# A change to a kernel

A Trainium2 kernel in Tile for eight cores. Each change is traced through the code before it is run; then its result is given, and at the end why.

## The inputs

From the reference program:

~~~python
kernel_name = 'mk_cond_seq_d2_seqx_r2_52c14e'
~~~

The reference program's inputs, by name, type and shape, before any split over the cores:

~~~text
x: bfloat16 [8, 512, 512]
cond_1024: bfloat16 [8, 512]
L0_cond_g1: bfloat16 [512]
L0_cond_w_ada1: bfloat16 [1024, 512]
L0_cond_b_ada1: bfloat16 [1024]
L0_cond_w_qkv: bfloat16 [1536, 512]
L0_cond_b_qkv: bfloat16 [1536]
L0_cond_w_proj: bfloat16 [512, 512]
L0_cond_b_proj: bfloat16 [512]
L0_cond_g2: bfloat16 [512]
L0_cond_w_ada2: bfloat16 [1024, 512]
L0_cond_b_ada2: bfloat16 [1024]
L0_cond_w_fc1: bfloat16 [2048, 512]
L0_cond_b_fc1: bfloat16 [2048]
L0_cond_w_fc2: bfloat16 [512, 2048]
L0_cond_b_fc2: bfloat16 [512]
L1_cond_norm1_w: bfloat16 [512]
L1_cond_film1_w: bfloat16 [512, 1024]
L1_cond_film1_b: bfloat16 [1024]
L1_cond_q_w: bfloat16 [512, 512]
L1_cond_q_b: bfloat16 [512]
L1_cond_k_w: bfloat16 [512, 512]
L1_cond_k_b: bfloat16 [512]
L1_cond_v_w: bfloat16 [512, 512]
L1_cond_v_b: bfloat16 [512]
L1_cond_proj_w: bfloat16 [512, 512]
L1_cond_proj_b: bfloat16 [512]
L1_cond_norm2_w: bfloat16 [512]
L1_cond_film2_w: bfloat16 [512, 1024]
L1_cond_film2_b: bfloat16 [1024]
L1_cond_mlp_w1: bfloat16 [512, 2048]
L1_cond_mlp_b1: bfloat16 [2048]
L1_cond_mlp_w2: bfloat16 [2048, 512]
L1_cond_mlp_b2: bfloat16 [512]
~~~

## The kernel

This version passes the check below. Parts that the changes do not touch are left out, as marked.

~~~python
from contextlib import ExitStack
from concourse import mybir
import concourse.bass as bass
from concourse.libnrt import PhysicalAddress, get_dma_mask_from_physical, logical_to_physical_core_id
from concourse.kernels.custom_comms.operand import DstId, remote_transfer
AF = mybir.ActivationFunctionType
ALU = mybir.AluOpType
AX = mybir.AxisListType
BF = mybir.dt.bfloat16
F16 = mybir.dt.float16
F32 = mybir.dt.float32
I16 = mybir.dt.int16
ALL8 = ("core_a", "core_b", "hbm")
AB = ("core_a", "core_b")
GROUPS = [list(range(8))]
def input_shard_spec():
    return {
        "x": (ALL8, None, None),
        "L0_cond_w_ada1": (ALL8, None),
        "L0_cond_b_ada1": (ALL8,),
        "L0_cond_w_ada2": (ALL8, None),
        "L0_cond_b_ada2": (ALL8,),
# ... lines 23 to 36 left out
def kernel(tc, ins, outs):
    nc = tc.nc
    out = outs[0]
    V, S, G, T = nc.vector, nc.scalar, nc.gpsimd, nc.tensor
    ET = mybir.EngineType
    L0 = lambda n: ins["L0_cond_" + n]
    L1 = lambda n: ins["L1_cond_" + n]
    with ExitStack() as es:
# ... lines 45 to 50 left out
        gp = es.enter_context(tc.psum_pool(name="gp", bufs=2))
        att = ExitStack()
        ap_ = att.enter_context(tc.psum_pool(name="ap", bufs=2))
        op_ = att.enter_context(tc.psum_pool(name="op", bufs=1))
# ... lines 55 to 58 left out
        def gps(dt=F32, n=512):
            return gp.tile([128, n], dt, name="g", tag="g")
        def load(eng, pool, shape, nm, ap):
            t = pool.tile(shape, BF, name=nm)
            eng.dma_start(out=t[:], in_=ap)
            return t
# ... lines 65 to 72 left out
        def brow(nm, ap):
            return load(nc.sync, cp, [128, 512], nm, ap.partition_broadcast(128))
        def after(dma, inst):
            tc.add_manual_dep(dma.ins, inst.ins.name,
                              mybir.DependencyInfo(mybir.DependencyClass.Sync, mybir.DependencyReason.DATA),
                              reason="keep bulk loads behind a small exchange")
        idb = cp.tile([128, 128], BF, name="idb")
        idf = cp.tile([128, 128], F32, name="idf")
        idh = cp.tile([128, 128], F16, name="idh")
        onf = cp.tile([128, 128], F32, name="onf")
        onbb = cp.tile([128, 128], BF, name="onbb")
# ... lines 84 to 91 left out
        cnt = cp.tile([1, 6], F32, name="cnt")
        for i, n in enumerate((1024 * 512, 1536 * 512, 1024 * 512, 512 * 512, 2048 * 512, 2048 * 512)):
            V.memset(cnt[:, i:i + 1], 1.0 / n)
        mhalf = cp.tile([128, 4], F32, name="mhalf")
        V.memset(mhalf[:], -0.5)
        m1536 = cp.tile([128, 1], F32, name="m1536")
        V.memset(m1536[:], -1536.0)
        p1536 = cp.tile([128, 1], F32, name="p1536")
        V.memset(p1536[:], 1536.0)
        selz = cp.tile([128, 4, 32], BF, name="selz")
# ... lines 102 to 104 left out
        bmask = cp.tile([128, 32], BF, name="bmask")
# ... lines 106 to 108 left out
        def rstd_of(ss, n):
            ms = sp.tile([128, 4], F32, name="ms", tag="ms")
            G.tensor_scalar(out=ms[:, :n], in0=ss, scalar1=1e-6, scalar2=None, op0=ALU.add)
            rs = sp.tile([128, 4], F32, name="rstd", tag="rstd")
            G.tensor_tensor(out=rs[:, :n], in0=ms[:, :n], in1=mhalf[:, :n], op=ALU.pow)
            return rs
        def transpose4(src, dst, eng, pool=None):
            ps = (pool or gps)(BF)
            for k in range(4):
                T.transpose(ps[:, 128 * k:128 * k + 128], src[:, 128 * k:128 * k + 128], idb[:])
            v = ps[:].rearrange("p (k c) -> p k c", c=128)
            if eng is S:
                S.activation(dst, v, AF.Copy)
            else:
                V.tensor_copy(dst, v)
        x1a = cp.tile([1, 8, 2], F32, name="x1a")
        x1b = cp.tile([1, 8, 4], F32, name="x1b")
        e1r = st.tile([1, 8, 128], BF, name="e1r")
        e2r = cp.tile([1, 8, 640], BF, name="e2r")
        w1_ = wp.tile([128, 8192], BF, name="w1", tag="w1")
        qkvT = w1_[:, 0:6144].rearrange("p (r f) -> p r f", r=8)
        projT = w1_[:, 6144:8192].rearrange("p (r f) -> p r f", r=8)
        fc1T = wp.tile([128, 8, 1024], BF, name="fc1T", tag="w2")
        fc2T = wp.tile([128, 8, 1024], BF, name="fc2T", tag="w3")
        aw = wp.tile([128, 8, 520], BF, name="aw")
        xdT = rp.tile([128, 4, 512], BF, name="xdT", tag="b")
        turn = [0]
        ring = [(ap_, "sc"), (op_, "po"), (ap_, "sc"), (op_, "pz")]
        def sps(dt=F32, n=512):
            turn[0] += 1
            pool, tag = ring[turn[0] % len(ring)]
            return pool.tile([128, n], dt, name="sps", tag=tag)
# ... lines 141 to 146 left out
        with ss_:
            def share(dst, src, i, acq, **kw):
                kw = kw or dict(repeat="R p f -> S p R f")
                inc = cc.remote_dma_broadcast_einops(dst, src, remote_sem=cc.sems[i], **kw)
                cc.wait_inc(cc.sems[i], inc, acquire=[acq])
            junk = st.tile([128, 1024], BF, name="junk")
            acc = st.tile([128, 2], F32, name="acc")
            accb = st.tile([128, 4], F32, name="accb")
            def sums(a, c0, n, dst, i):
                ps = sps()
                T.matmul(ps[0:1, 0:n], onf[:, 0:1], a[:, 0:n], start=True, stop=True)
                x = st.tile([1, 4], F32, name="x1s%d" % i)
                r = V.tensor_tensor(out=x[:, 0:n], in0=ps[0:1, 0:n], in1=cnt[:, c0:c0 + n], op=ALU.mult)
                share(dst[:], x[:, 0:n], i, dst[:])
                return r
            V.tensor_reduce(out=acc[:, 0:1], in_=wa1[:], axis=AX.X, op=ALU.add, apply_absolute_value=True)
            S.activation(junk[:, 0:768], wqkv[:], AF.Abs, accum_out=acc[:, 1:2])
            cm = st.tile([8, 4], F32, name="cm")
# ... lines 165 to 168 left out
            xt = rp.tile([128, 4, 512], BF, name="xt")
# ... lines 170 to 178 left out
            wpj = s2.tile([128, 4, 256], BF, name="wpj")
# ... lines 180 to 182 left out
            stg = cp.tile([56, 128], BF, name="stg")
# ... lines 184 to 197 left out
            cqh = st.tile([8, 512], F16, name="cqh")
            cq = st.tile([8, 512], BF, name="cq")
            V.tensor_scalar(out=cqh[:], in0=cc_[:], scalar1=cm[:, 2:3], scalar2=1536.0, op0=ALU.mult, op1=ALU.add)
            V.tensor_scalar(out=cq[:], in0=cqh[:], scalar1=1536.0, scalar2=cm[:, 1:2], op0=ALU.subtract, op1=ALU.mult)
            cT = s2.tile([128, 2, 4, 8], BF, name="cT")
# ... lines 203 to 212 left out
            def scales(xr, n, nm):
                ps = sps()
                T.matmul(ps[:, 0:8 * n], onf[0:1, :], xr[:].rearrange("p r f -> p (r f)"), start=True, stop=True)
                isw = cp.tile([128, n], F32, name="isw" + nm)
                sw = cp.tile([128, n], F32, name="sw" + nm)
                V.tensor_reduce(out=isw[:], in_=ps[:, 0:8 * n].rearrange("p (r f) -> p f r", r=8), axis=AX.X,
                                op=ALU.add)
                V.tensor_scalar(out=isw[:], in0=isw[:], scalar1=1e-5, scalar2=None, op0=ALU.max)
                V.reciprocal(sw[:], isw[:])
                return isw, sw
            def tern(w, sc, n, nm, pool=st):
                y = pool.tile([128, n], F16, name="y" + nm)
                V.tensor_scalar(out=y[:], in0=w[:], scalar1=sc, scalar2=1536.0, op0=ALU.mult, op1=ALU.add)
                V.tensor_scalar(out=y[:], in0=y[:], scalar1=1537.0, scalar2=1535.0, op0=ALU.min, op1=ALU.max)
                return y
            def tpost(y, nb):
                ps = sps(F16, 1024)
                for j in range(nb):
                    T.transpose(ps[:, 128 * j:128 * j + 128], y[:, 128 * j:128 * j + 128], idh[:])
                return ps
            def tpevac(ps, nb, dst, eng):
                v = ps[:, 0:128 * nb].rearrange("p (j c) -> p j c", c=128)
                if eng is V:
                    V.tensor_scalar(out=dst, in0=v, scalar1=1536.0, scalar2=None, op0=ALU.subtract)
                else:
                    S.activation(dst, v, AF.Identity, bias=m1536[:, 0:1])
            ssx = st.tile([128, 4], F32, name="ssx")
# ... lines 240 to 242 left out
            xn = rp.tile([128, 4, 512], BF, name="xn", tag="a")
# ... lines 244 to 246 left out
            a1T = st.tile([128, 4, 128], BF, name="a1T")
# ... lines 248 to 253 left out
            e1 = st.tile([8, 128], BF, name="e1")
# ... lines 255 to 257 left out
            qkvS = st.tile([128, 768], BF, name="qkvS")
# ... lines 259 to 265 left out
            def tpb(srcs, nm):
                ps = sps(BF, 1024)
                for j, s in enumerate(srcs):
                    T.transpose(ps[:, 128 * j:128 * j + 128], s, idb[:])
                r = s2.tile([128, 128 * len(srcs)], BF, name=nm)
                S.activation(r[:], ps[:, 0:128 * len(srcs)], AF.Copy)
                return r
# ... lines 273 to 279 left out
            vec = cp.tile([128, 56], F32, name="vec")
            vqb = cp.tile([128, 8], BF, name="vqb")
            projS = st.tile([128, 256], BF, name="projS")
# ... lines 283 to 286 left out
            vrep = s2.tile([128, 4, 8], BF, name="vrep")
            V.tensor_copy(vrep[:], vqb[:, 4:8].unsqueeze(2).to_broadcast([128, 4, 8]))
            pe2 = ap_.tile([128, 1024], F32, name="pe2", tag="sc")
            paw = ap_.tile([128, 1024], F32, name="paw", tag="sc")
# ... lines 291 to 294 left out
            def modrows(er, gb, nm, pool, eng):
                ps = pool()
                T.matmul(ps[:], onb[0:1, :], er[:, 0:4, 0:128], start=True, stop=True)
                a = cp.tile([128, 512], BF, name="modA" + nm)
# ... lines 299 to 301 left out
                b = cp.tile([128, 512], BF, name="modB" + nm)
# ... lines 303 to 308 left out
            xm = [wk_.tile([128, 512], BF, name="xm", tag="xm", bufs=4) for _ in range(4)]
            mq = [sp.tile([128, 3, 2], F32, name="mq", tag="mq") for _ in range(2)]
            ym = [None] * 4
            def mul_a(t, E=V):
                E.tensor_tensor(out=xm[t][:], in0=xn[:, t], in1=A1[:], op=ALU.mult)
            def add_b(t, E=V):
                E.tensor_tensor(out=xm[t][:], in0=xm[t][:], in1=B1[:], op=ALU.add)
# ... lines 316 to 327 left out
            a2T = s2.tile([128, 4, 128], BF, name="a2T")
# ... lines 329 to 338 left out
            e2 = s2.tile([8, 640], BF, name="e2")
            e2f = s2.tile([8, 640], F32, name="e2f")
            aws = s2.tile([128, 520], BF, name="aws")
# ... lines 342 to 352 left out
            def amax(t):
                V.tensor_reduce(out=mq[t // 2][:, 0, t % 2:t % 2 + 1], in_=xm[t][:], axis=AX.X, op=ALU.max,
                                apply_absolute_value=True)
            def step(p):
                V.tensor_scalar(out=mq[p][:, 1], in0=mq[p][:, 0], scalar1=1e-5, scalar2=1.0 / 127, op0=ALU.max,
                                op1=ALU.mult)
            def inv(p):
                V.reciprocal(mq[p][:, 2], mq[p][:, 1])
            def qy(t, E):
                ym[t] = wk_.tile([128, 512], F16, name="qy", tag="qy", bufs=3)
                s_ = mq[t // 2][:, 2, t % 2:t % 2 + 1]
                if E is S:
                    S.activation(ym[t][:], xm[t][:], AF.Identity, scale=s_, bias=p1536[:, 0:1])
                else:
                    V.tensor_scalar(out=ym[t][:], in0=xm[t][:], scalar1=s_, scalar2=1536.0, op0=ALU.mult, op1=ALU.add)
            xqs = [None] * 4
            def finq(t):
                xq = xqs[t] = wk_.tile([128, 512], BF, name="xq", tag="xq", bufs=3)
                V.tensor_scalar(out=xq[:], in0=ym[t][:], scalar1=1536.0, scalar2=mq[t // 2][:, 1, t % 2:t % 2 + 1],
                                op0=ALU.subtract, op1=ALU.mult)
            def fint(t, eng):
                transpose4(xqs[t][:], xdT[:, :, 128 * t:128 * t + 128], eng)
# ... lines 375 to 391 left out
            WQ = qkvT.rearrange("p (k h) c -> p k (h c)", h=2)
            WP = projT.rearrange("p (k h) c -> p k (h c)", h=2)
            qT = rp.tile([128, 4, 512], BF, name="qT", tag="c")
            kT = rp.tile([128, 4, 512], BF, name="kT", tag="d")
            vv = rp.tile([128, 4, 512], BF, name="vv", tag="e")
            isa = lambda i: iswa[:, i:i + 1]
            isb = lambda i: iswb[:, i:i + 1]
            def proj_q(g, hf):
                tk = slice(256 * hf, 256 * hf + 256)
                ps = gps(n=256)
                for k in range(4):
                    T.matmul(ps[:], WQ[:, k, 128 * g:128 * g + 128], xdT[:, k, tk], start=(k == 0), stop=(k == 3))
                V.tensor_scalar(out=qT[:, g, tk], in0=ps[:], scalar1=isa(1), scalar2=col("bqk", g), op0=ALU.mult,
                                op1=ALU.add)
            def proj_k(g, c=slice(0, 512)):
                ps = gps(n=c.stop - c.start)
                for k in range(4):
                    T.matmul(ps[:], WQ[:, k, 512 + 128 * g:640 + 128 * g], xdT[:, k, c], start=(k == 0), stop=(k == 3))
                V.tensor_scalar(out=kT[:, g, c], in0=ps[:], scalar1=isa(1), scalar2=col("bqk", 4 + g), op0=ALU.mult,
                                op1=ALU.add)
            def proj_v(t, ps):
                for k in range(4):
                    T.matmul(ps[:], xdT[:, k, 128 * t:128 * t + 128], WQ[:, k, 1024:1536], start=(k == 0),
                             stop=(k == 3))
            def evac_v(t, ps):
                V.scalar_tensor_tensor(out=vv[:, t], in0=ps[:], scalar=isa(1), in1=bvb[:], op0=ALU.mult, op1=ALU.add)
            col = lambda nm, i: vec[:, rows[nm] + i:rows[nm] + i + 1]
            vps = [op_.tile([128, 512], F32, name="vps", tag=tg) for tg in ("po", "pz")]
# ... lines 420 to 427 left out
        def values2(t):
            ps = vps[1] if t == 1 else gps()
            proj_v(t, ps)
            evac_v(t, ps)
        yf1 = [s2.tile([128, 1024], F16, name="yf1")]
        yf2 = s2.tile([128, 1024], F16, name="yf2")
        G.tensor_scalar(out=yf1[0][:], in0=wf1[:], scalar1=swb[:, 2:3], scalar2=1536.0, op0=ALU.mult, op1=ALU.add)
        G.tensor_scalar(out=yf1[0][:], in0=yf1[0][:], scalar1=1535.0, scalar2=1537.0, op0=ALU.max, op1=ALU.min)
        def tern_fc2():
            G.tensor_scalar(out=yf2[:], in0=wf2[:], scalar1=swb[:, 3:4], scalar2=1536.0, op0=ALU.mult, op1=ALU.add)
            G.tensor_scalar(out=yf2[:], in0=yf2[:], scalar1=1535.0, scalar2=1537.0, op0=ALU.max, op1=ALU.min)
        fc1S = s2.tile([128, 1024], BF, name="fc1S")
        def share_fc1():
            ps = gps(F16, 1024)
            for j in range(8):
                T.transpose(ps[:, 128 * j:128 * j + 128], yf1[0][:, 128 * j:128 * j + 128], idh[:])
            tpevac(ps, 8, fc1S[:].rearrange("p (c j) -> p j c", j=8), V)
            share(fc1T[:], fc1S[:], 6, fc1T[:])
        def share_fc2():
            fc2S = s2.tile([128, 2, 512], BF, name="fc2S")
            ps = gps(F16, 1024)
            for j in range(8):
                T.transpose(ps[:, 128 * j:128 * j + 128], yf2[:, 128 * j:128 * j + 128], idh[:])
            tpevac(ps, 8, fc2S[:].rearrange("p k (c j) -> p j k c", j=4), V)
            share(fc2T[:], fc2S[:].rearrange("p k f -> p (k f)"), 8, fc2T[:])
        e2b = cp.tile([128, 8, 128], BF, name="e2b")
        bvp = cp.tile([128, 512], BF, name="bvp")
        A2 = cp.tile([128, 512], BF, name="modA2")
        B2 = e2b[:, 4:8].rearrange("p r c -> p (r c)")
        ucol = cp.tile([128, 4], F32, name="ucol")
        fcol = [cp.tile([128, 8], F32, name="fcol%d" % i) for i in range(2)]
        e2d = nc.dram_tensor("e2d", [8, 640], BF, kind="Internal").ap()
# ... lines 460 to 462 left out
        def second_rows():
            ps = gps()
            for i in range(2):
                for r in range(8):
                    T.matmul(ps[:, 8 * i + r:8 * i + r + 1], e2r[:, r, 128 + 128 * i:256 + 128 * i], onb[0:1, 0:1],
                             start=True, stop=True)
            yield
            for i, nm in ((0, "n1"), (1, "n2")):
                f = fcol[i]
                V.scalar_tensor_tensor(out=f[:, 0:4], in0=ps[:, 8 * i:8 * i + 4], scalar=1.0,
                                       in1=vec[:, rows[nm]:rows[nm] + 4], op0=ALU.add, op1=ALU.mult)
                V.tensor_copy(f[:, 4:8], ps[:, 8 * i + 4:8 * i + 8])
            yield
            V.scalar_tensor_tensor(out=A2[:], in0=e2b[:, 0:4].rearrange("p r c -> p (r c)"), scalar=1.0, in1=g2b[:],
                                   op0=ALU.add, op1=ALU.mult)
            V.tensor_copy(ucol[:].rearrange("p (h t) -> p h t", h=2), aw[:, 0:2, 256:258])
        late = {}
        def keep_warm(n):
            ps = gps()
            for _ in range(n):
                T.matmul(ps[:], idb[:], bvb[:], start=True, stop=True)
        oT = [rp.tile([128, 4, 256], BF, name="oT%d" % i, tag="f%d" % i) for i in range(2)]
        zs = [cp.tile([128, 256], BF, name="zs%d" % i) for i in range(2)]
        odT = rp.tile([128, 4, 512], BF, name="odT", tag="a")
        x1, x2, x3 = [None] * 4, [None] * 4, [None] * 4
        xdT2 = rp.tile([128, 4, 512], BF, name="xdT2", tag="b")
        SC0 = 32 ** -0.5
        def sumsq(xs, E=S):
            n = len(xs)
            ss = sp.tile([128, 2], F32, name="ss", tag="ss")
            for i, x in enumerate(xs):
                j = wk_.tile([128, 512], BF, name="sqj", tag="qj")
                if E is V:
                    V.scalar_tensor_tensor(out=j[:], in0=x[:], scalar=1.0 / 512, in1=x[:], op0=ALU.mult, op1=ALU.mult,
                                           accum_out=ss[:, i:i + 1])
                    continue
                S.activation(j[:], x[:], AF.Square, scale=512 ** -0.5, accum_out=ss[:, i:i + 1])
            return rstd_of(ss[:, 0:n], n)
        def quant2(xs, dsts, E=V):
            m = sp.tile([128, 3, 2], F32, name="q2", tag="q2")
            for i, x in enumerate(xs):
                V.tensor_reduce(out=m[:, 0, i:i + 1], in_=x[:], axis=AX.X, op=ALU.max, apply_absolute_value=True)
            V.tensor_scalar(out=m[:, 1], in0=m[:, 0], scalar1=1e-5, scalar2=1.0 / 127, op0=ALU.max, op1=ALU.mult)
            V.reciprocal(m[:, 2], m[:, 1])
            ys = []
            for i, x in enumerate(xs):
                y = wk_.tile([128, 512], F16, name="qy", tag="qy", bufs=3)
                if i and E is S:
                    S.activation(y[:], x[:], AF.Identity, scale=m[:, 2, i:i + 1], bias=p1536[:, 0:1])
                else:
                    V.tensor_scalar(out=y[:], in0=x[:], scalar1=m[:, 2, i:i + 1], scalar2=1536.0, op0=ALU.mult, op1=ALU.add)
                ys.append(y)
            for i, y in enumerate(ys):
                V.tensor_scalar(out=dsts[i][:], in0=y[:], scalar1=1536.0, scalar2=m[:, 1, i:i + 1], op0=ALU.subtract,
                                op1=ALU.mult)
        def attn_pair(hf, pool, E=V):
            ts = (2 * hf, 2 * hf + 1)
            tt = lambda t: slice(128 * t, 128 * t + 128)
            def t4(x):
                ps = pool(BF)
                for k in range(4):
                    T.transpose(ps[:, 128 * k:128 * k + 128], x[:, 128 * k:128 * k + 128], idb[:])
                return ps
            def evac(dst, pss, E=V):
                for t, ps in zip(ts, pss):
                    v = ps[:].rearrange("p (k c) -> p k c", c=128)
                    if E is S and t == ts[1]:
                        S.activation(dst[:, :, tt(t)], v, AF.Copy)
                    else:
                        V.tensor_copy(dst[:, :, tt(t)], v)
            pzs, xb = [], []
            for i, t in enumerate(ts):
                tk = slice(128 * i, 128 * i + 128)
                pz = pool(BF, 1024)
                T.transpose(pz[:, 512:640], zs[hf][:, tk], idb[:])
                for g in range(4):
                    T.transpose(pz[:, 128 * g:128 * g + 128], oT[hf][:, g, tk], idb[:])
                pzs.append(pz)
                x = res.tile([128, 512], F32, name="res", tag="res")
                G.tensor_tensor(out=x[:], in0=xt[:, t], in1=bpb[:], op=ALU.add)
                xb.append(x)
            yield
            rz = sp.tile([128, 2, 4, 4], F32, name="rz", tag="rz")
            ot = []
            for i in range(2):
                zv = pzs[i][:, 512:640].rearrange("p (h r) -> p r h", h=4)
                V.reciprocal(rz[:, i, :, 0:2], zv[:, 0:4, 2:4])
                V.reciprocal(rz[:, i, :, 2:4], zv[:, 0:4, 0:2])
            for i in range(2):
                o = wk_.tile([128, 512], BF, name="ot", tag="ot")
                V.tensor_tensor(out=o[:].rearrange("p (a d) -> p a d", d=32),
                                in0=pzs[i][:, 0:512].rearrange("p (a d) -> p a d", d=32),
                                in1=rz[:, i].rearrange("p g h -> p (g h)").unsqueeze(2).to_broadcast([128, 16, 32]),
                                op=ALU.mult)
                ot.append(o)
            yield
            oq = [wk_.tile([128, 512], BF, name="oq", tag="oq") for _ in ts]
            quant2(ot, oq)
            yield
            pss = [t4(oq[0])]
            yield
            pss.append(t4(oq[1]))
            yield
            evac(odT, pss)
            yield
            pss = []
            for t in ts:
                ps = pool()
                for k in range(4):
                    T.matmul(ps[:], odT[:, k, tt(t)], WP[:, k], start=(k == 0), stop=(k == 3))
                pss.append(ps)
                yield
            for i, t in enumerate(ts):
                x1[t] = res.tile([128, 512], F32, name="res", tag="res")
                V.scalar_tensor_tensor(out=x1[t][:], in0=pss[i][:], scalar=isb(1), in1=xb[i][:], op0=ALU.mult, op1=ALU.add)
            rs = sumsq([x1[t] for t in ts], S if hf else V)
            yield
            xm = [wk_.tile([128, 512], BF, name="xm", tag="xm", bufs=4) for _ in ts]
            for i, t in enumerate(ts):
                V.scalar_tensor_tensor(out=xm[i][:], in0=x1[t][:], scalar=rs[:, i:i + 1], in1=A2[:], op0=ALU.mult,
                                       op1=ALU.mult)
                G.tensor_tensor(out=x1[t][:], in0=x1[t][:], in1=bf2b[:], op=ALU.add)
            for i in range(2):
                V.tensor_tensor(out=xm[i][:], in0=xm[i][:], in1=B2, op=ALU.add)
            xq = [wk_.tile([128, 512], BF, name="xq", tag="xq", bufs=3) for _ in ts]
            quant2(xm, xq, S if hf else V)
            yield
            pss = [t4(xq[0])]
            yield
            pss.append(t4(xq[1]))
            yield
            evac(xdT2, pss, S if hf else V)
        pp = att.enter_context(tc.sbuf_pool(name="pp", bufs=4, reuse_waits="tile"))
        fb = att.enter_context(tc.sbuf_pool(name="fb", bufs=1, reuse_waits="tile"))
        units = [(hf, g, kp, pr) for hf in range(2) for g in range(4) for kp in range(2) for pr in range(2)]
        P = {}
        def scores(i):
            hf, g, kp, _ = units[2 * i]
            sc = [ap_.tile([128, 2, 2, 256], F32, name="sc", tag="sc") for _ in range(2)]
            for kt in range(2):
                k0 = 128 * (2 * kp + kt)
                for h in range(4):
                    hp = slice(32 * h, 32 * h + 32)
                    T.matmul(sc[h // 2][:, h % 2, kt], kT[hp, g, k0:k0 + 128], qT[hp, g, 256 * hf:256 * hf + 256],
                             start=True, stop=True)
            for pr in range(2):
                p = P[2 * i + pr] = pp.tile([128, 2, 2, 256], BF, name="pt", tag="pt")
                S.activation(p[:], sc[pr][:], AF.Exp, scale=SC0)
        pacc = {}
        def av(e):
            hf, g, kp, pr = units[e]
            if kp == 0 and pr == 0:
                pacc["o"] = op_.tile([128, 256], F32, name="po", tag="po")
                if g == 0:
                    pacc["z"] = op_.tile([128, 256], F32, name="pz", tag="pz")
            po, pz = pacc["o"], pacc["z"]
            for k2 in range(2):
                kt = 2 * kp + k2
                for j in range(2):
                    h = 2 * pr + j
                    T.matmul(po[32 * h:32 * h + 32, :], vv[:, kt, 128 * g + 32 * h:128 * g + 32 * h + 32], P[e][:, j, k2],
                             start=(kt == 0), stop=(kt == 3))
                for j in range(2):
                    z = 32 * ((2 * pr + j + 2) % 4)
                    T.matmul(pz[z:z + 32, :], selz[:, g], P[e][:, j, k2], start=(kt == 0 and g == 0),
                             stop=(kt == 3 and g == 3))
            if (kp, pr) == (1, 1):
                S.activation(oT[hf][:, g], po[:], AF.Copy)
                if g == 3:
                    V.tensor_copy(zs[hf][:], pz[:])
        nrm = cp.tile([128, 4], F32, name="nrm")
        def norms(src, n, i, c):
            ps = gps(n=n)
            for g in range(4):
                T.matmul(ps[32 * g:32 * g + 32, :], bmask[:], sqs[src, g][:, c], start=True, stop=True)
            V.tensor_reduce(out=nrm[:, i:i + 1], in_=ps[:], axis=AX.X, op=ALU.max)
        sqs = {}
        def square(src, g, c):
            if (src, g) not in sqs:
                sqs[src, g] = pp.tile([128, 512], BF, name="sq", tag="sq", bufs=8)
            G.tensor_tensor(out=sqs[src, g][:, c], in0=(qT, kT)[src][:, g, c], in1=(qT, kT)[src][:, g, c], op=ALU.mult)
        def guard_flag(hf):
            c = slice(256 * hf, 256 * hf + 256)
            norms(0, 256, 0, c)
            yield
            if hf == 0:
                norms(1, 512, 1, slice(0, 512))
                yield
            V.tensor_tensor(out=nrm[:, 2:3], in0=nrm[:, 0:1], in1=nrm[:, 1:2], op=ALU.mult)
            ps = gp.tile([1, 128], F32, name="g", tag="g")
            T.transpose(ps[:], nrm[:, 2:3], idf[:])
            V.tensor_reduce(out=nrm[0:1, 3:4], in_=ps[:], axis=AX.X, op=ALU.max)
            flag = cp.tile([1, 1], mybir.dt.int32, name="flag%d" % hf)
            V.tensor_scalar(out=flag[:], in0=nrm[0:1, 3:4], scalar1=64.0 * 64.0 * 32.0, scalar2=None, op0=ALU.is_gt)
            late["flag", hf] = flag
        def true_max(hf):
            fl = nc.values_load(late["flag", hf][:], min_val=0, max_val=1,
                                skip_runtime_bounds_check_because="is_gt gives 0 or 1")
            flat = lambda t: t[:].rearrange("p g c -> p (g c)")
            with tc.If(fl > 0, preferred_fallthrough_block=False):
                V.memset(zs[hf][:], 1.0)
                with tc.For_i(0, 4) as g, tc.For_i(0, 2) as t:
                    qg = fb.tile([128, 128], BF, name="qg", tag="qg")
                    V.tensor_copy(qg[:], flat(qT)[:, bass.ds(g * 512 + t * 128 + 256 * hf, 128)])
                    kg = fb.tile([128, 512], BF, name="kg", tag="kg")
                    V.tensor_copy(kg[:], flat(kT)[:, bass.ds(g * 512, 512)])
                    vg = fb.tile([128, 4, 128], BF, name="vg", tag="vg")
                    V.tensor_copy(vg[:], vv[:, :, bass.ds(g * 128, 128)])
                    og = fb.tile([128, 128], BF, name="og", tag="og")
                    for h in range(4):
                        hp = slice(32 * h, 32 * h + 32)
                        ps = gps()
                        T.matmul(ps[:], qg[hp, :], kg[hp, :], start=True, stop=True)
                        m = fb.tile([128, 4], F32, name="fm", tag="fm")
                        V.tensor_reduce(out=m[:, 0:1], in_=ps[:], axis=AX.X, op=ALU.max)
                        V.tensor_scalar(out=m[:, 1:2], in0=m[:, 0:1], scalar1=-SC0, scalar2=None, op0=ALU.mult)
                        p = fb.tile([128, 512], BF, name="fp", tag="fp")
                        S.activation(p[:], ps[:], AF.Exp, bias=m[:, 1:2], scale=SC0, accum_out=m[:, 2:3])
                        V.reciprocal(m[:, 3:4], m[:, 2:3])
                        V.tensor_scalar(out=p[:], in0=p[:], scalar1=m[:, 3:4], scalar2=None, op0=ALU.mult)
                        pT = fb.tile([128, 4, 128], BF, name="fpT", tag="fpT")
                        transpose4(p[:], pT[:], V)
                        po = gps(n=128)
                        for kt in range(4):
                            T.matmul(po[hp, :], vg[:, kt, 32 * h:32 * h + 32], pT[:, kt], start=(kt == 0),
                                     stop=(kt == 3))
                        V.tensor_copy(og[hp, :], po[hp, :])
                    V.tensor_copy(flat(oT[hf])[:, bass.ds(g * 256 + t * 128, 128)], og[:])
        def seq(*fs):
            for f in fs:
                r = f()
                if r is not None:
                    yield from r
                yield
        qa, qb = slice(0, 256), slice(256, 512)
        rows2 = second_rows()
        gA, gB = guard_flag(0), guard_flag(1)
        oA, oB = attn_pair(0, gps), attn_pair(1, lambda *a: gps6(*a))
        def kproj(g):
            proj_k(g)
            square(1, g, slice(0, 512))
        def qproj(g, hf):
            proj_q(g, hf)
            square(0, g, (qa, qb)[hf])
        go_ = lambda g: (lambda: next(g, None))
        warm = lambda: keep_warm(2)
        plan = {
            0: [lambda: kproj(1), lambda: qproj(1, 0), tern_fc2], 1: [lambda: values2(2), lambda: values2(3), lambda: kproj(2)],
            2: [lambda: qproj(2, 0), go_(rows2)], 3: [go_(rows2), share_fc1],
            4: [lambda: kproj(3), lambda: qproj(3, 0)], 5: [go_(rows2), lambda: qproj(0, 1), go_(gA)],
            6: [lambda: qproj(1, 1), go_(gA), share_fc2], 7: [go_(gA), lambda: qproj(2, 1)],
            8: [go_(oA), go_(oA), go_(oA)], 9: [warm, lambda: qproj(3, 1)], 10: [go_(oA), go_(oA), go_(oA)],
            11: [go_(gB), go_(oA), go_(gB), go_(oA)], 12: [go_(oA), go_(oA), warm], 13: [warm], 14: [warm], 15: [go_(oA), go_(oA), go_(oA)],
        }
        n = len(units) // 2
# ... lines 718 to 720 left out
        proj_v(1, vps[1])
        keep_warm(2)
        fint(2, V)
        fint(3, V)
# ... lines 725 to 730 left out
        for i in range(n):
# ... lines 732 to 735 left out
            av(2 * i)
            av(2 * i + 1)
            if i == 7:
                for _ in rows2:
                    pass
                cstack.close()
                true_max(0)
        for f in (gB, oA):
            for _ in f:
                pass
        keep_warm(3)
        true_max(1)
        att.close()
        g6 = es.enter_context(tc.psum_pool(name="g6", bufs=6, reuse_waits="tile"))
        hp_ = es.enter_context(tc.sbuf_pool(name="hp", bufs=1, reuse_waits="tile"))
        def gps6(dt=F32, n=512):
            return g6.tile([128, n], dt, name="g6", tag="g6")
        F1 = fc1T[:].rearrange("p (k h) c -> p k (h c)", h=2)
# ... lines 754 to 757 left out
        def fc(hf, W, src, bias, scale, absmax):
            tk = slice(256 * hf, 256 * hf + 256)
            hT[hf] = hp_.tile([128, 16, 256], BF, name="hT", tag="hT%d" % hf)
            if absmax:
                trs[hf] = hp_.tile([128, 4, 256], BF, name="tr", tag="tr", bufs=2)
            for j in range(16):
                ps = gps6(n=256)
                for k in range(4):
                    T.matmul(ps[:], W[:, k, 128 * j:128 * j + 128], src[:, k, tk], start=(k == 0), stop=(k == 3))
                if scale is None:
                    S.activation(hT[hf][:, j], ps[:], AF.Gelu, bias=col(bias, j))
                else:
                    S.activation(hT[hf][:, j], ps[:], AF.Gelu, bias=col(bias, j), scale=scale)
                yield
        def habs(hf, c):
            ab = trs[hf]
            if c > 0:
                ab = hp_.tile([128, 4, 256], BF, name="ab", tag="ab", bufs=2)
            V.tensor_scalar(out=ab[:].bitcast(I16), in0=hT[hf][:, 4 * c:4 * c + 4].bitcast(I16), scalar1=0x7FFF,
                            scalar2=None, op0=ALU.bitwise_and)
            if c > 0:
                V.tensor_tensor(out=trs[hf][:], in0=trs[hf][:], in1=ab[:], op=ALU.max)
        def hquant(hf):
# ... lines 781 to 788 left out
            m = hm[hf] = sp.tile([128, 8], F32, name="hm", tag="hm")
# ... lines 790 to 792 left out
            dg = [wk_.tile([128, 128], BF, name="dg", tag="dg") for _ in range(2)]
            for i in range(2):
                V.tensor_scalar(out=dg[i][:], in0=idb[:], scalar1=m[:, 4 + i:5 + i], scalar2=None, op0=ALU.mult)
            sq = sp.tile([128, 2], BF, name="hs", tag="hs")
# ... lines 797 to 802 left out
            sb = wk_.tile([128, 256], BF, name="sb", tag="sb")
# ... lines 804 to 807 left out
            def scaled(c, E):
                hy = hp_.tile([128, 4, 256], F16, name="hy", tag="hy", bufs=3)
                E.tensor_tensor(out=hy[:], in0=hT[hf][:, 4 * c:4 * c + 4],
                                in1=sb[:].unsqueeze(1).to_broadcast([128, 4, 256]), op=ALU.mult)
                return hy
# ... lines 813 to 818 left out
        def fc2(t):
            hf, i = t // 2, t % 2
            ps = gps6()
            for j in range(16):
                T.matmul(ps[:], hT[hf][:, j, 128 * i:128 * i + 128], F2[:, j], start=(j == 0), stop=(j == 15))
                if j % 4 == 3:
                    yield
            x2[t] = res.tile([128, 512], F32, name="res", tag="res")
            V.scalar_tensor_tensor(out=x2[t][:], in0=ps[:], scalar=hm[hf][:, 6 + i:7 + i], in1=x1[t][:], op0=ALU.mult,
                                   op1=ALU.add)
        hT1 = rp.tile([128, 4, 512], BF, name="hT1", tag="c")
        hT2 = rp.tile([128, 4, 512], BF, name="hT2", tag="b")
        def filmed(x, t, dst, f, E=V):
            rs = sumsq([x])
            yield
            xn_ = wk_.tile([128, 512], BF, name="xnf", tag="xn1")
# ... lines 835 to 845 left out
        TT = rp.tile([128, 4, 512], BF, name="TT", tag="d")
        vp = rp.tile([128, 4, 512], BF, name="vp", tag="e")
        def l1_tt(hf):
            tk = slice(256 * hf, 256 * hf + 256)
            for g in range(4):
                ps = gps6(n=256)
                for k in range(4):
                    T.matmul(ps[:], aw[:, 2 * k + g // 2, 128 * (g % 2):128 * (g % 2) + 128], hT1[:, k, tk],
                             start=(k == 0), stop=(k == 3))
                S.activation(TT[:, g, tk], ps[:], AF.Identity, bias=ucol[:, g:g + 1])
        def l1_vp(t):
            ps = gps6()
            for k in range(4):
                T.matmul(ps[:], hT1[:, k, 128 * t:128 * t + 128], aw[:, 2 * k:2 * k + 2, 264:520], start=(k == 0),
                         stop=(k == 3))
            S.activation(vp[:, t], ps[:], AF.Copy)
            G.tensor_tensor(out=x2[t][:], in0=x2[t][:], in1=bvp[:], op=ALU.add)
        def l1_attn(t):
# ... lines 864 to 867 left out
            m = sp.tile([128, 4], F32, name="am", tag="am")
            V.tensor_reduce(out=m[:, 0:1], in_=ps[:], axis=AX.X, op=ALU.max)
            V.tensor_scalar(out=m[:, 1:2], in0=m[:, 0:1], scalar1=-sc, scalar2=None, op0=ALU.mult)
            p = wk_.tile([128, 512], BF, name="p1", tag="p1", bufs=3)
            S.activation(p[:], ps[:], AF.Exp, bias=m[:, 1:2], scale=sc, accum_out=m[:, 2:3])
            yield
            pT = wk_.tile([128, 4, 128], BF, name="pT", tag="pT")
# ... lines 875 to 881 left out
            x3[t] = res.tile([128, 512], F32, name="res", tag="res")
            V.scalar_tensor_tensor(out=x3[t][:], in0=po[:], scalar=m[:, 3:4], in1=x2[t][:], op0=ALU.mult, op1=ALU.add)
        def mlp1_out(t):
            hf, i = t // 2, t % 2
            ov = out.rearrange("b (p t) f -> p b t f", t=4)
            for c in ((slice(0, 512),) if t < 2 else (slice(0, 256), slice(256, 512))):
# ... lines 888 to 893 left out
                ot = hp_.tile([128, n], BF, name="fo", tag="fo%d%d" % (t, c.start))
                V.tensor_tensor(out=ot[:], in0=ps[:], in1=x3[t][:, c], op=ALU.add)
                pieces.append((ot[:], gas[t][c.start // 256], ov[:, :, t, c]))
        m1 = wp.tile([128, 4, 2048], BF, name="m1", tag="w1")
        m2 = wp.tile([128, 16, 512], BF, name="m2", tag="w2")
        slots = lambda v: v.rearrange("p (r f) -> p r f", r=8)
# ... lines 900 to 903 left out
        pieces = []
        def go(main, *others):
            i = 0
            for _ in main:
                for g, at in others:
                    for a in at:
                        if a == i:
                            next(g, None)
                i += 1
            for g, at in others:
                for a in at:
                    if a >= i:
                        next(g, None)
        for _ in range(3):
            next(oB)
        def each(f, *args):
            for a in args:
                f(*a)
                yield
        bA, bB = each(habs, *[(0, c) for c in range(4)]), each(habs, *[(1, c) for c in range(4)])
        go(fc(0, F1, xdT2, "bf1", isb(2), True), (bA, (4,)), (oB, (6, 7, 7)), (bA, (7,)), (oB, (8, 8, 8, 15)))
        keep_warm(14)
        for f in (oB, bA):
            for _ in f:
                pass
        for h in range(2):
            nc.sync.dma_start(out=m1[:, :, 1024 * h:1024 * h + 1024],
# ... lines 931 to 933 left out
        go(fc(1, F1, xdT2, "bf1", isb(2), True), (hA, (4, 4)), (bB, (5,)), (hA, (8, 8, 9)), (bB, (9,)), (hA, (10, 11, 12)), (bB, (13, 15)))
# ... lines 935 to 945 left out
        for _ in hB:
# ... lines 947 to 954 left out
        for _ in fm[0], fm[1]:
# ... lines 956 to 958 left out
        for _ in fm[2]:
# ... lines 960 to 962 left out
        for _ in fm[3]:
            pass
        at = [l1_attn(t) for t in range(4)]
        fl = []
        def second_film(t):
            fl.append(filmed(x3[t], t, hT2, fcol[1]))
            if t < 3:
                next(fl[t])
# ... lines 971 to 997 left out
        def bias2(t):
            G.tensor_tensor(out=x3[t][:], in0=x3[t][:], in1=mb2b[:], op=ALU.add)
# ... lines 1000 to 1026 left out
~~~

## The check

Each version is built for the chip and then run in the instruction-level simulator with its race detector on. The run must end, and the outputs must be finite and agree with the reference within bounds. A version can fail by a data race, a semaphore race, a deadlock, NaN or inf, wrong values, a read of memory that it has not written, or a refusal by the build. The simulator fills memory that was never written with NaN and refuses most reads of bytes that still belong to an earlier tile. Tile gives a tile its slot at its first write; tiles of one tag take their slots in the order in which the code first writes them, while other ready work may be reordered; a deadlock over slots is found when the kernel is built.

## Change 1, to the kernel above

~~~diff
--- before.py
+++ after.py
@@ -499,15 +499,16 @@
                 S.activation(j[:], x[:], AF.Square, scale=512 ** -0.5, accum_out=ss[:, i:i + 1])
             return rstd_of(ss[:, 0:n], n)
         def quant2(xs, dsts, E=V):
+            n = len(xs)
             m = sp.tile([128, 3, 2], F32, name="q2", tag="q2")
             for i, x in enumerate(xs):
                 V.tensor_reduce(out=m[:, 0, i:i + 1], in_=x[:], axis=AX.X, op=ALU.max, apply_absolute_value=True)
-            V.tensor_scalar(out=m[:, 1], in0=m[:, 0], scalar1=1e-5, scalar2=1.0 / 127, op0=ALU.max, op1=ALU.mult)
-            V.reciprocal(m[:, 2], m[:, 1])
+            V.tensor_scalar(out=m[:, 1, 0:n], in0=m[:, 0, 0:n], scalar1=1e-5, scalar2=1.0 / 127, op0=ALU.max, op1=ALU.mult)
+            V.reciprocal(m[:, 2, 0:n], m[:, 1, 0:n])
             ys = []
             for i, x in enumerate(xs):
                 y = wk_.tile([128, 512], F16, name="qy", tag="qy", bufs=3)
-                if i and E is S:
+                if E is S:
                     S.activation(y[:], x[:], AF.Identity, scale=m[:, 2, i:i + 1], bias=p1536[:, 0:1])
                 else:
                     V.tensor_scalar(out=y[:], in0=x[:], scalar1=m[:, 2, i:i + 1], scalar2=1536.0, op0=ALU.mult, op1=ALU.add)
@@ -515,8 +516,8 @@
             for i, y in enumerate(ys):
                 V.tensor_scalar(out=dsts[i][:], in0=y[:], scalar1=1536.0, scalar2=m[:, 1, i:i + 1], op0=ALU.subtract,
                                 op1=ALU.mult)
-        def attn_pair(hf, pool, E=V):
-            ts = (2 * hf, 2 * hf + 1)
+        def attn_out(ts, pool, E=V):
+            hf, n = ts[0] // 2, len(ts)
             tt = lambda t: slice(128 * t, 128 * t + 128)
             def t4(x):
                 ps = pool(BF)
@@ -526,13 +527,13 @@
             def evac(dst, pss, E=V):
                 for t, ps in zip(ts, pss):
                     v = ps[:].rearrange("p (k c) -> p k c", c=128)
-                    if E is S and t == ts[1]:
+                    if E is S:
                         S.activation(dst[:, :, tt(t)], v, AF.Copy)
                     else:
                         V.tensor_copy(dst[:, :, tt(t)], v)
             pzs, xb = [], []
-            for i, t in enumerate(ts):
-                tk = slice(128 * i, 128 * i + 128)
+            for t in ts:
+                tk = slice(128 * (t % 2), 128 * (t % 2) + 128)
                 pz = pool(BF, 1024)
                 T.transpose(pz[:, 512:640], zs[hf][:, tk], idb[:])
                 for g in range(4):
@@ -544,11 +545,11 @@
             yield
             rz = sp.tile([128, 2, 4, 4], F32, name="rz", tag="rz")
             ot = []
-            for i in range(2):
+            for i in range(n):
                 zv = pzs[i][:, 512:640].rearrange("p (h r) -> p r h", h=4)
                 V.reciprocal(rz[:, i, :, 0:2], zv[:, 0:4, 2:4])
                 V.reciprocal(rz[:, i, :, 2:4], zv[:, 0:4, 0:2])
-            for i in range(2):
+            for i in range(n):
                 o = wk_.tile([128, 512], BF, name="ot", tag="ot")
                 V.tensor_tensor(out=o[:].rearrange("p (a d) -> p a d", d=32),
                                 in0=pzs[i][:, 0:512].rearrange("p (a d) -> p a d", d=32),
@@ -559,10 +560,10 @@
             oq = [wk_.tile([128, 512], BF, name="oq", tag="oq") for _ in ts]
             quant2(ot, oq)
             yield
-            pss = [t4(oq[0])]
-            yield
-            pss.append(t4(oq[1]))
-            yield
+            pss = []
+            for i in range(n):
+                pss.append(t4(oq[i]))
+                yield
             evac(odT, pss)
             yield
             pss = []
@@ -575,61 +576,69 @@
             for i, t in enumerate(ts):
                 x1[t] = res.tile([128, 512], F32, name="res", tag="res")
                 V.scalar_tensor_tensor(out=x1[t][:], in0=pss[i][:], scalar=isb(1), in1=xb[i][:], op0=ALU.mult, op1=ALU.add)
-            rs = sumsq([x1[t] for t in ts], S if hf else V)
+            rs = sumsq([x1[t] for t in ts], E)
             yield
             xm = [wk_.tile([128, 512], BF, name="xm", tag="xm", bufs=4) for _ in ts]
             for i, t in enumerate(ts):
                 V.scalar_tensor_tensor(out=xm[i][:], in0=x1[t][:], scalar=rs[:, i:i + 1], in1=A2[:], op0=ALU.mult,
                                        op1=ALU.mult)
                 G.tensor_tensor(out=x1[t][:], in0=x1[t][:], in1=bf2b[:], op=ALU.add)
-            for i in range(2):
+            for i in range(n):
                 V.tensor_tensor(out=xm[i][:], in0=xm[i][:], in1=B2, op=ALU.add)
             xq = [wk_.tile([128, 512], BF, name="xq", tag="xq", bufs=3) for _ in ts]
-            quant2(xm, xq, S if hf else V)
-            yield
-            pss = [t4(xq[0])]
-            yield
-            pss.append(t4(xq[1]))
-            yield
-            evac(xdT2, pss, S if hf else V)
+            quant2(xm, xq)
+            yield
+            pss = []
+            for i in range(n):
+                pss.append(t4(xq[i]))
+                yield
+            evac(xdT2, pss, E)
         pp = att.enter_context(tc.sbuf_pool(name="pp", bufs=4, reuse_waits="tile"))
         fb = att.enter_context(tc.sbuf_pool(name="fb", bufs=1, reuse_waits="tile"))
-        units = [(hf, g, kp, pr) for hf in range(2) for g in range(4) for kp in range(2) for pr in range(2)]
+        def unit(i):
+            if i < 8:
+                return 0, i // 2, range(2 * (i % 2), 2 * (i % 2) + 2), slice(0, 256)
+            t = (i - 8) // 4
+            return 1, (i - 8) % 4, range(4), slice(128 * t, 128 * t + 128)
         P = {}
         def scores(i):
-            hf, g, kp, _ = units[2 * i]
-            sc = [ap_.tile([128, 2, 2, 256], F32, name="sc", tag="sc") for _ in range(2)]
-            for kt in range(2):
-                k0 = 128 * (2 * kp + kt)
+            hf, g, kts, c = unit(i)
+            nq = c.stop - c.start
+            sc = [ap_.tile([128, 2, len(kts), nq], F32, name="sc", tag="sc") for _ in range(2)]
+            for k, kt in enumerate(kts):
                 for h in range(4):
                     hp = slice(32 * h, 32 * h + 32)
-                    T.matmul(sc[h // 2][:, h % 2, kt], kT[hp, g, k0:k0 + 128], qT[hp, g, 256 * hf:256 * hf + 256],
-                             start=True, stop=True)
+                    T.matmul(sc[h // 2][:, h % 2, k], kT[hp, g, 128 * kt:128 * kt + 128],
+                             qT[hp, g, 256 * hf + c.start:256 * hf + c.stop], start=True, stop=True)
             for pr in range(2):
-                p = P[2 * i + pr] = pp.tile([128, 2, 2, 256], BF, name="pt", tag="pt")
+                p = P[i, pr] = pp.tile([128, 2, len(kts), nq], BF, name="pt", tag="pt")
                 S.activation(p[:], sc[pr][:], AF.Exp, scale=SC0)
         pacc = {}
-        def av(e):
-            hf, g, kp, pr = units[e]
-            if kp == 0 and pr == 0:
-                pacc["o"] = op_.tile([128, 256], F32, name="po", tag="po")
+        def av(i, pr):
+            hf, g, kts, c = unit(i)
+            nq = c.stop - c.start
+            if pr == 0 and kts[0] == 0:
+                if hf == 0 or g % 2 == 0:
+                    pacc["o"] = op_.tile([128, 256 // nq, nq], F32, name="po", tag="po")
                 if g == 0:
-                    pacc["z"] = op_.tile([128, 256], F32, name="pz", tag="pz")
-            po, pz = pacc["o"], pacc["z"]
-            for k2 in range(2):
-                kt = 2 * kp + k2
+                    pacc["z"] = op_.tile([128, nq], F32, name="pz", tag="pz")
+            po, pz = pacc["o"][:, g % 2 if hf else 0], pacc["z"]
+            for k, kt in enumerate(kts):
                 for j in range(2):
                     h = 2 * pr + j
-                    T.matmul(po[32 * h:32 * h + 32, :], vv[:, kt, 128 * g + 32 * h:128 * g + 32 * h + 32], P[e][:, j, k2],
+                    T.matmul(po[32 * h:32 * h + 32, :], vv[:, kt, 128 * g + 32 * h:128 * g + 32 * h + 32], P[i, pr][:, j, k],
                              start=(kt == 0), stop=(kt == 3))
                 for j in range(2):
                     z = 32 * ((2 * pr + j + 2) % 4)
-                    T.matmul(pz[z:z + 32, :], selz[:, g], P[e][:, j, k2], start=(kt == 0 and g == 0),
+                    T.matmul(pz[z:z + 32, :], selz[:, g], P[i, pr][:, j, k], start=(kt == 0 and g == 0),
                              stop=(kt == 3 and g == 3))
-            if (kp, pr) == (1, 1):
-                S.activation(oT[hf][:, g], po[:], AF.Copy)
+            if pr == 1 and kts[-1] == 3:
+                if hf == 0:
+                    S.activation(oT[0][:, g], po[:], AF.Copy)
+                elif g % 2:
+                    S.activation(oT[1][:, g - 1:g + 1, c], pacc["o"][:], AF.Copy)
                 if g == 3:
-                    V.tensor_copy(zs[hf][:], pz[:])
+                    V.tensor_copy(zs[hf][:, c], pz[:])
         nrm = cp.tile([128, 4], F32, name="nrm")
         def norms(src, n, i, c):
             ps = gps(n=n)
@@ -655,15 +664,16 @@
             flag = cp.tile([1, 1], mybir.dt.int32, name="flag%d" % hf)
             V.tensor_scalar(out=flag[:], in0=nrm[0:1, 3:4], scalar1=64.0 * 64.0 * 32.0, scalar2=None, op0=ALU.is_gt)
             late["flag", hf] = flag
-        def true_max(hf):
+        def true_max(ts):
+            hf, c0 = ts[0] // 2, 128 * (ts[0] % 2)
             fl = nc.values_load(late["flag", hf][:], min_val=0, max_val=1,
                                 skip_runtime_bounds_check_because="is_gt gives 0 or 1")
             flat = lambda t: t[:].rearrange("p g c -> p (g c)")
             with tc.If(fl > 0, preferred_fallthrough_block=False):
-                V.memset(zs[hf][:], 1.0)
-                with tc.For_i(0, 4) as g, tc.For_i(0, 2) as t:
+                V.memset(zs[hf][:, c0:c0 + 128 * len(ts)], 1.0)
+                with tc.For_i(0, 4) as g, tc.For_i(0, len(ts)) as t:
                     qg = fb.tile([128, 128], BF, name="qg", tag="qg")
-                    V.tensor_copy(qg[:], flat(qT)[:, bass.ds(g * 512 + t * 128 + 256 * hf, 128)])
+                    V.tensor_copy(qg[:], flat(qT)[:, bass.ds(g * 512 + t * 128 + (256 * hf + c0), 128)])
                     kg = fb.tile([128, 512], BF, name="kg", tag="kg")
                     V.tensor_copy(kg[:], flat(kT)[:, bass.ds(g * 512, 512)])
                     vg = fb.tile([128, 4, 128], BF, name="vg", tag="vg")
@@ -687,7 +697,7 @@
                             T.matmul(po[hp, :], vg[:, kt, 32 * h:32 * h + 32], pT[:, kt], start=(kt == 0),
                                      stop=(kt == 3))
                         V.tensor_copy(og[hp, :], po[hp, :])
-                    V.tensor_copy(flat(oT[hf])[:, bass.ds(g * 256 + t * 128, 128)], og[:])
+                    V.tensor_copy(flat(oT[hf])[:, bass.ds(g * 256 + t * 128 + c0, 128)], og[:])
         def seq(*fs):
             for f in fs:
                 r = f()
@@ -697,7 +707,9 @@
         qa, qb = slice(0, 256), slice(256, 512)
         rows2 = second_rows()
         gA, gB = guard_flag(0), guard_flag(1)
-        oA, oB = attn_pair(0, gps), attn_pair(1, lambda *a: gps6(*a))
+        late["pool"] = gps
+        lp = lambda *a: late["pool"](*a)
+        oA, oB, oC = attn_out((0, 1), gps), attn_out((2,), lp, S), attn_out((3,), lp, S)
         def kproj(g):
             proj_k(g)
             square(1, g, slice(0, 512))
@@ -711,10 +723,11 @@
             2: [lambda: qproj(2, 0), go_(rows2)], 3: [go_(rows2), share_fc1],
             4: [lambda: kproj(3), lambda: qproj(3, 0)], 5: [go_(rows2), lambda: qproj(0, 1), go_(gA)],
             6: [lambda: qproj(1, 1), go_(gA), share_fc2], 7: [go_(gA), lambda: qproj(2, 1)],
-            8: [go_(oA), go_(oA), go_(oA)], 9: [warm, lambda: qproj(3, 1)], 10: [go_(oA), go_(oA), go_(oA)],
-            11: [go_(gB), go_(oA), go_(gB), go_(oA)], 12: [go_(oA), go_(oA), warm], 13: [warm], 14: [warm], 15: [go_(oA), go_(oA), go_(oA)],
+            8: [go_(oA), go_(oA), go_(oA)], 9: [warm, lambda: qproj(3, 1)], 10: [go_(oA), go_(oA), go_(oA), go_(gB)],
+            11: [go_(gB), go_(oA), go_(oA)], 12: [go_(oA), go_(oB), go_(oB), go_(oA)], 13: [warm], 14: [warm],
+            15: [go_(oA), go_(oA), go_(oA), go_(oB)],
         }
-        n = len(units) // 2
+        n = 16
         scores(0)
         finq(2)
         finq(3)
@@ -733,18 +746,21 @@
                 scores(i + 1)
             for f in plan.get(i, ()):
                 f()
-            av(2 * i)
-            av(2 * i + 1)
+            av(i, 0)
+            av(i, 1)
             if i == 7:
                 for _ in rows2:
                     pass
                 cstack.close()
-                true_max(0)
-        for f in (gB, oA):
-            for _ in f:
-                pass
+                true_max((0, 1))
+            if i == 11:
+                for _ in gB:
+                    pass
+                true_max((2,))
+        for _ in oA:
+            pass
         keep_warm(3)
-        true_max(1)
+        true_max((3,))
         att.close()
         g6 = es.enter_context(tc.psum_pool(name="g6", bufs=6, reuse_waits="tile"))
         hp_ = es.enter_context(tc.sbuf_pool(name="hp", bufs=1, reuse_waits="tile"))
@@ -914,16 +930,20 @@
                 for a in at:
                     if a >= i:
                         next(g, None)
-        for _ in range(3):
-            next(oB)
+        late["pool"] = gps6
         def each(f, *args):
             for a in args:
                 f(*a)
                 yield
         bA, bB = each(habs, *[(0, c) for c in range(4)]), each(habs, *[(1, c) for c in range(4)])
-        go(fc(0, F1, xdT2, "bf1", isb(2), True), (bA, (4,)), (oB, (6, 7, 7)), (bA, (7,)), (oB, (8, 8, 8, 15)))
-        keep_warm(14)
-        for f in (oB, bA):
+        next(oC)
+        next(oC)
+        next(oB)
+        next(oB)
+        go(fc(0, F1, xdT2, "bf1", isb(2), True), (oC, (0,)), (oB, (1, 2)), (oC, (6, 6, 9, 10)), (oB, (10,)), (oC, (11,)),
+           (oB, (14, 14)))
+        keep_warm(8)
+        for f in (oC, bA):
             for _ in f:
                 pass
         for h in range(2):
~~~

### Trace

1. Hunks, in order.
 - `quant2`: `n = len(xs)` narrows the `q2` columns; `if E is S` now covers index 0.
 - `attn_pair` becomes `attn_out(ts, pool, E)`: loops over `range(n)`, offset `128 * (t % 2)`, one transpose and one yield per tile.
 - `units` becomes `unit(i)`: i < 8 takes 256 queries and two key tiles; i >= 8 takes 128 queries and four key tiles. The `sc`, `pt`, `po` and `pz` shapes follow.
 - `true_max(ts)`: the offset `c0`, and `For_i(0, len(ts))`.
 - Generators `oA`, `oB`, `oC`, with `late["pool"]` switched from `gps` to `gps6`.
 - `plan` is retimed; `true_max((2,))` is added after i == 11, and `true_max((3,))` after the loop.
 - The `go` schedule of `fc(0)` is retimed; `keep_warm(14)` becomes 8.

2. `quant2` with one tile: `m[:, 0, 0:1]` is written by the reduce, and the two following operations read only `0:n`. No unwritten column is read, and the old full-width form would have read one. `rz[:, i]` is written for i < n and read for i < n. The scale passed to ScalarE is a [128,1] slice, which the engine accepts.

3. Score shapes. For i = 8, `sc` is [128, 2, 4, 128] F32, 4096 bytes: two banks, one per `h % 2`. Do two row tiles now share a bank? Head 0 writes `sc[0][:, 0]`, head 1 `sc[0][:, 1]`, heads 2 and 3 the two banks of `sc[1]`. Each row tile has its own bank, so no two row tiles write one bank at the same time, which the Trainium skill (PSUM) forbids. `pt` stays at 2048 bytes per partition.

4. Accumulation in `po`. For hf = 1, heads of g = 0 accumulate in `[:, 0]` and of g = 1 in `[:, 1]` of one bank. Does the `start` of g = 1 spoil g = 0? The Trainium skill (PSUM) says the start clears written bits over bank and quadrant, not data. Unit 8 has all four key tiles, so g = 0 has stopped before unit 9 starts; nothing adds to it again. The copy `oT[1][:, g - 1:g + 1, c]` is [128, 2, 128], matching `pacc["o"]`. `pz` starts only at g = 0, kt = 0 in each quadrant, and runs to g = 3. Sums are right.

5. Are queries projected in time? `scores(i + 1)` precedes the plan of i. `scores(8)` at i = 7 needs `qproj(0, 1)` from plan 5; `scores(9)` plan 6; `scores(10)` at i = 9 needs plan 7; `scores(11)` at i = 10 needs `qproj(3, 1)` from plan 9. Units 12 to 15 reuse these. `kproj(3)` ran at plan 4.

6. Flag. `gB` has one yield. Plan 10 runs `norms(0, 256, 0, c)`, after the squares of plan 9; plan 11 writes `late["flag", 1]`. Both `true_max((2,))` and `true_max((3,))` read it afterwards. The narrowed `memset` on `zs[hf]` and the `oT` store cover just the tile of `c0`.

7. Slots of pool `gp`, two buffers under tag "g". The steps of `oA` (n = 2) by yield: 1 two `pz` tiles; 2 `ot` frees them; 3 `quant2`; 4 and 5 transposes; 6 evacuation frees both; 7 first projection matmul, holding one tile; 8 second, holding two; 9 `x1[t]` reads `pss[i]` and frees both; 10 `quant2`; 11, 12 transposes; 13 evacuation.
 Plan 8 runs steps 1 to 3, plan 10 steps 4 to 6 (then `gB`, whose tile is reduced at once). Plan 11 is `[go_(gB), go_(oA), go_(oA)]`: the flag's tile is read at once, then steps 7 and 8. At the end of plan 11 both "g" slots hold `pss[0]` and `pss[1]`.

8. What is next on tag "g"? `av(11, 0)` and `av(11, 1)` use `op_` only. `for _ in gB` adds nothing, since `gB` is exhausted. Then comes `true_max((2,))`, whose body does `ps = gps()` followed by `T.matmul(ps[:], qg[hp, :], kg[hp, :], ...)`, and later `transpose4` and `po = gps(n=128)`. The first of these needs a "g" slot. The readers that release the two slots are `V.scalar_tensor_tensor(out=x1[t][:], in0=pss[i][:], ...)` in step 9, first reached at plan 12 (`go_(oA)`), after the whole conditional block.

9. Can the readers run ahead of the block? They depend on step 7 and 8 matmuls, `xb` and an `x1` slot, not on the block, so by data alone they could. But the `tc.If` with its two `For_i` loops is scheduled as a discrete unit, and code written after it lies beyond the branch. Instructions inside cannot interleave with outside ones. If later instructions stay behind the branch, the first matmul inside needs a release that lies after the block itself: a cycle over slots, whatever the runtime flag is. Whether the scheduler can hoist step 9 before the branch is not shown; that is the remaining doubt.

10. Did the previous placement have this state? `true_max(0)` at i = 7 came before any `oA` step, with `rows2` drained and `gA` complete, so "g" held nothing. `true_max(1)` came after `oA` was drained. The old plan 11 also stopped `oA` at step 8, but plan 12's step 9 followed with no conditional between. The new block falls into precisely that gap.

11. The other new block, `true_max((3,))`: plan 12 runs `oA` 9, `oB` 1 and 2, `oA` 10; plan 15 runs `oA` 11 to 13 and `oB` 3. `oB` step 2 frees its `pz` tile and step 3 holds none. "g" is empty there.

12. The tail. `late["pool"] = gps6` precedes `oC` step 1 and `oB` step 4. `go` runs `oC` 3 at 0, `oB` 6 and 7, `oC` 4 to 7, `oB` 8, `oC` 8, `oB` 9 and 10; `oC` is drained before `fc(1)` reads `xdT2` columns 256:512. `fc(0)` reads columns 0:256, completed by `oA` 13. Six slots carry at most a few held tiles. `oB` step 1 reads `zs[1]` and `oT[1]` columns 0:128, written by unit 11 and possibly by `true_max((2,))`. The `res` buffer count is in left-out lines; the peak of live tiles, `x1[0]`, `x1[1]`, two `xb` and two new `x1`, is unchanged.

13. Weighing. Arithmetic, indices and PSUM accumulation hold up. The one fault is that the conditional after i = 11 asks for "g" slots while both are held by tiles read only later. It is independent of data and would be met at build time. The forecast is a slot deadlock, with a pass possible only if the scheduler moves step 9's reads ahead of the branch.

Verdict before the run: it deadlocks (chance of passing: 23 in 100).

### Result

The version deadlocked.

~~~text
concourse.bass_interp.DeadlockException: Deadlock detected!
Tile g_1485 (needed by I-1452, BassTileConditionalBlock from kernel.py::672) is waiting for a slot of tag 'g' (without tag= or offset=, a tile's tag is its name) of pool 'gp' (bufs=2); all of that tag's slots are held by g_1401, g_1406.
If the tiles on a line above must be live at the same time, raise bufs= for their tag or give some of them another tag.
Core 0, ins I-1576, InstMatmult from kernel.py::611 deadlocked waiting for instruction I-1452, BassTileConditionalBlock from kernel.py::672 to start in instruction I-1576
Core 0, ins I-1577, InstMatmult from kernel.py::611 deadlocked waiting for instruction I-1576, InstMatmult from kernel.py::611 to start in instruction I-1577
Core 0, ins I-1578, InstMatmult from kernel.py::611 deadlocked waiting for instruction I-1576, InstMatmult from kernel.py::611 to start in instruction I-1578
Core 0, ins I-1581, InstMatmult from kernel.py::611 deadlocked waiting for instruction I-1577, InstMatmult from /op
~~~

## Trying a fix

Step 8 found this fault. `g_1485` is the first `ps = gps()` in the conditional of `true_max((2,))`; `g_1401` and `g_1406` are `pss[0]` and `pss[1]` of `oA`. The plan must place their `x1` reads before block I-1452.

~~~diff
--- before.py
+++ after.py
@@ -725,5 +725,5 @@
             6: [lambda: qproj(1, 1), go_(gA), share_fc2], 7: [go_(gA), lambda: qproj(2, 1)],
             8: [go_(oA), go_(oA), go_(oA)], 9: [warm, lambda: qproj(3, 1)], 10: [go_(oA), go_(oA), go_(oA), go_(gB)],
-            11: [go_(gB), go_(oA), go_(oA)], 12: [go_(oA), go_(oB), go_(oB), go_(oA)], 13: [warm], 14: [warm],
+            11: [go_(gB), go_(oA), go_(oA), go_(oA)], 12: [go_(oB), go_(oB), go_(oA)], 13: [warm], 14: [warm],
             15: [go_(oA), go_(oA), go_(oA), go_(oB)],
         }
~~~

Plan 11 now ends with the two `x1` reads, so both slots of tag `g` can be released before the conditional. The total of `oA` steps and the order of `res` tiles stay as they were. Plan 12 still runs `oB` twice before the tenth step of `oA`. The remaining risk is a second fault in the tail, where `oB` and `oC` each hold an `rstd` tile at once and the buffer count of that pool is in left-out lines. Chance of passing: 85 in 100.

The patched version passed the check.

The run confirms that the schedule builds and passes the check; it was not run on a chip. The patch cures the fault and gives up only step nine's place after the block. The cause's "must place their `x1` reads before block" is too strong: moving `oA` steps seven and eight to plan 12 would also leave the slots empty. That the three tiles are those named is likely, since the message gives only ids; the patch, which moves only step nine, bears it out.

## Why change 1 failed

A block scheduled as one unit needs its slots before it starts, so a release written after it comes too late if the instructions it waits for stay behind the block. With bufs=2, both slots were held until the reads of step nine. The message shows that the block itself waits. Before the change no conditional stood between plan 11 and plan 12, so nothing asked for a slot there before step nine.

On a chip. The build stops while the instructions are being ordered, so no program exists and nothing reaches a chip.

The trace in hindsight. Steps 7 to 9 decided it, and they hold. Step 12 is false in listing the peak as "`x1[0]`, `x1[1]`, two `xb` and two new `x1`": that is six, but writing one new `x1` ends the use of its `xb` before the next is written, so five are live at once, before and after the change; its "unchanged" stands. Step 12 is also incomplete in "written by unit 11": the copy `oT[1][:, g - 1:g + 1, c]` runs at odd g, so unit 9 writes g = 0 and 1 and unit 11 writes g = 2 and 3. Both units come before plan 12, so nothing turns on it. Step 2 is incomplete on "The scale passed to ScalarE": both printed calls of `quant2` in `attn_out` leave `E` at V, so neither takes that branch.

The result settles step 9's doubt: `oA` step nine was not hoisted above the block. It also refines step 9, as the waiter is the conditional block as a whole. Step 12 left the `res` buffer count open, on left-out lines. The passing run shows that the other schedule changes, together with the moved step, meet the check.

To carry over. When a conditional whose body takes slots of a shared tag is inserted between generator steps, count the tiles of that tag still waiting for a reader at that point, and check that enough of the readers come before the conditional to leave it the slots it needs.
